# A change to a kernel

A Trainium2 kernel in raw Bass. Each change is traced through the code before it is run; then its result is given, and at the end why.

## The inputs

From the reference program:

~~~python
kernel_name = 'mk_conv_seq_d2_conv_nhwc768_r2_0c302d'
_drawn_inputs = setup_inputs
def setup_inputs(seed: int=0):
    np.random.seed(seed)
    _w = jnp.asarray
    def _rec_inputs():
        import jax
        import jax.numpy as jnp
        _gk = jax.random.key(seed)
        x = -2.692e-05 + 0.9999 * jax.random.normal(jax.random.fold_in(_gk, 1), (4, 45, 90, 384), jnp.float32)
        return x
    x = _rec_inputs()
    def _L0_conv_setup():
        import jax, jax.numpy as jnp
        import numpy as np
        NUM_BLOCKS = 8
        BLOCK = 48
        FACTOR = 1
        LAM = 0.01
        FRAC = 1.0
        SCALE = 0.02
        def _softshrink(v, lam):
            return jnp.where(v > lam, v - lam, jnp.where(v < -lam, v + lam, 0.0))
        key = jax.random.key(seed)
        k1, k2, k3, k4, k5 = jax.random.split(key, 5)
        B, H, W, C = (4, 45, 90, 384)
        x = jax.random.normal(k1, (B, H, W, C), jnp.float32)
        w1 = SCALE * jax.random.normal(k2, (2, NUM_BLOCKS, BLOCK, BLOCK * FACTOR), jnp.float32)
        b1 = SCALE * jax.random.normal(k3, (2, NUM_BLOCKS, BLOCK * FACTOR), jnp.float32)
        w2 = SCALE * jax.random.normal(k4, (2, NUM_BLOCKS, BLOCK * FACTOR, BLOCK), jnp.float32)
        b2 = SCALE * jax.random.normal(k5, (2, NUM_BLOCKS, BLOCK), jnp.float32)
        return {'x': x, 'w1': w1, 'b1': b1, 'w2': w2, 'b2': b2}
    _L0_conv_all = _L0_conv_setup()
    _L0_conv_in = {k: v for k, v in _L0_conv_all.items() if k in ('w1', 'b1', 'w2', 'b2')}
    del _L0_conv_all
    def _L1_conv_setup():
        import jax, jax.numpy as jnp
        import numpy as np
        NUM_BLOCKS = 8
        SPARSITY = 0.01
        HARD_FRAC = 1.0
        HSF = 1
        SCALE = 0.02
        def _softshrink(v, lam):
            return jnp.sign(v) * jnp.maximum(jnp.abs(v) - lam, 0.0)
        key = jax.random.key(seed)
        ks = jax.random.split(key, 5)
        B, H, W, C = (4, 45, 90, 384)
        nb, bs = (NUM_BLOCKS, C // NUM_BLOCKS)
        x = jax.random.normal(ks[0], (B, H, W, C), jnp.float32)
        w1 = SCALE * jax.random.normal(ks[1], (2, nb, bs, bs * HSF), jnp.float32)
        b1 = SCALE * jax.random.normal(ks[2], (2, nb, bs * HSF), jnp.float32)
        w2 = SCALE * jax.random.normal(ks[3], (2, nb, bs * HSF, bs), jnp.float32)
        b2 = SCALE * jax.random.normal(ks[4], (2, nb, bs), jnp.float32)
        return {'x': x, 'w1': w1, 'b1': b1, 'w2': w2, 'b2': b2}
    _L1_conv_all = _L1_conv_setup()
    _L1_conv_in = {k: v for k, v in _L1_conv_all.items() if k in ('w1', 'b1', 'w2', 'b2')}
    del _L1_conv_all
    return {'x': x, 'L0_conv_w1': _L0_conv_in['w1'], 'L0_conv_b1': _L0_conv_in['b1'], 'L0_conv_w2': _L0_conv_in['w2'], 'L0_conv_b2': _L0_conv_in['b2'], 'L1_conv_w1': _L1_conv_in['w1'], 'L1_conv_b1': _L1_conv_in['b1'], 'L1_conv_w2': _L1_conv_in['w2'], 'L1_conv_b2': _L1_conv_in['b2']}
def setup_inputs(seed=0):
    import zlib
    import numpy as np
    out = dict(_drawn_inputs(seed))
    spreads = {}
    factors = {'L0_conv_w1': 8.0,
     'L0_conv_b1': 8.0,
     'L0_conv_w2': 8.0,
     'L0_conv_b2': 8.0,
     'L1_conv_w1': 4.64,
     'L1_conv_b1': 8.0,
     'L1_conv_w2': 3.845,
     'L1_conv_b2': 3.753}
    for name, (base, spread) in spreads.items():
        noise = np.random.default_rng([zlib.crc32(name.encode()), seed]).standard_normal(out[name].shape)
        drawn = base * np.exp(spread * noise) if base else spread * noise
        out[name] = jnp.asarray(drawn.astype(out[name].dtype))
    for name, factor in factors.items():
        out[name] = (out[name] * factor).astype(out[name].dtype)
    return out
~~~

## The kernel

This version passes the check below. Parts that the changes do not touch are left out, as marked.

~~~python
from contextlib import ExitStack
import numpy as np
import concourse.bass as bass
from concourse import mybir
F32 = mybir.dt.float32
F32R = mybir.dt.float32r
ALU = mybir.AluOpType
ACT = mybir.ActivationFunctionType
B, H, W, C = 4, 45, 90, 384
KW = (H // 2 + 1)
KWP = KW + 1
BS = 48
NBLK = C // BS
LAM = 0.01
HH = H // 2 + 1
T2 = 64
PR = T2 + H
SUBS = 2
ITERS = B // SUBS
STEPK = 4
# ... lines 21 to 31 stand in the diff
    norm = 1 / np.sqrt(H * W)
    live = (kw < KW)
    parts = {}
    def put(name, rows):
        full = np.zeros((128, rows.shape[1]))
# ... lines 37 to 52 left out
    both = np.zeros((PR, 2 * H))
# ... lines 54 to 57 left out
        rows = np.stack([np.cos(aw.T) * weight[:, None], sign * np.sin(aw.T) * weight[:, None]], 1).reshape(2 * KWP, W)
        put(name, np.concatenate([rows, rows], 0))
    put("ident", np.eye(128))
    sign = np.ones((128, 1))
    sign[BS:2 * BS] = -1
    put("sign", sign)
    at, where = 0, {}
    for name, a in parts.items():
# ... lines 66 to 71 stand in the diff
        sb = lambda name, shape, dt=F32: ctx.enter_context(nc.sbuf_tensor(name, shape, dt))
        sem = lambda name: ctx.enter_context(nc.semaphore(name))
        scr_f = [nc.dram_tensor(f"scr_f{s}", (H, 2 * KWP, C), F32, kind="Internal").ap() for s in range(SUBS)]
        scr_i = [[nc.dram_tensor(f"scr_i{l}{s}", (2, 2 * KWP, (HH, H)[l], C), F32, kind="Internal").ap()
                  for s in range(SUBS)] for l in range(2)]
        img = [sb(f"img{s}", [128, H, C]) for s in range(SUBS)]
        cst = sb("cst", [128, const.shape[1]])
        K = {n: cst[:, a:a + m] for n, (a, m) in where.items()}
        iw_hi = {n: sb(f"{n}_hi", [128, W], F32R) for n in ("w_pos", "w_neg", "w_one")}
# ... lines 81 to 96 stand in the diff
        img_clr = [sem(f"img{s}_cleared") for s in range(SUBS)]
        ps_clr, wfix = sem("psum_cleared"), sem("weights_cleared")
# ... lines 99 to 105 stand in the diff
                                               "b_act", "b_dve", "c_act", "c_dve", "d_clip", "d_ss", "t_act", "t_dve",
# ... lines 107 to 131 stand in the diff
            return [2 * j, 2 * j + 1][: H - 2 * j]
        def dve_copy(dst, src):
            return nc.vector.tensor_copy(dst, src)
        def dve_relu(dst, src):
            return nc.vector.tensor_scalar(dst, src, 0.0, None, ALU.max)
        def dve_mid(dve, l, s, it):
            m, nb = mid[l], (2, 4)[l]
            def d_ss(n):
                for q in range(nb):
                    dve.wait_ge(m["d_clip"], n * nb + q + 1)
# ... lines 142 to 149 left out
            def e_lo(n):
                for q in range(nb):
                    dve.wait_ge(m["e_hi"], n * nb + q + 1)
                    rows = (T2 + 2 * HH, 2 * H)[l]
                    nc.vector.tensor_tensor(et[0:rows, q % 2, 1, :], ps[0:rows, 4 + q, 0:C],
                                            et[0:rows, q % 2, 0, :].bitcast(F32), ALU.subtract).then_inc(m["e_lo"], 1)
            def first(i):
                n = mid_count(it, s, i)
                for q in range(1, nb, 2):
                    a_copy(dve, dve_copy, l, n, q, "a_dve")
                for q in range(1, nb, 2):
                    b_copy(dve, dve_copy, l, n, q, "b_dve")
                for q in range(1, nb, 2):
                    c_relu(dve, dve_relu, l, n, q, "c_dve")
            def rest(i):
                n = mid_count(it, s, i)
                d_ss(n)
# ... lines 167 to 173 stand in the diff
                d_ss(o)
                for q in range(1, nb, 2):
                    b_copy(dve, dve_copy, l, n, q, "b_dve")
                for q in range(1, nb, 2):
                    t_copy(dve, dve_copy, l, o, q, "t_dve")
                for q in range(1, nb, 2):
# ... lines 180 to 194 stand in the diff
                nc.vector.tensor_copy(dst, src).then_inc(fw_dve, 1)
        def a_copy(eng, copy, l, n, q, done):
            nb = (2, 4)[l]
            eng.wait_ge(mid[l]["a_mm"], n * nb + q + 1)
            if l == 0:
                dst, src = z[0:PR, q, 0:C], ps[0:PR, q, 0:C]
            else:
                dst = z[0:PR, q // 2, :].rearrange("p (b r c) -> p b r c", r=2, c=BS)[:, :, q % 2, :]
                src = ps[0:PR, q, 0:C].rearrange("p (b c) -> p b c", c=BS)
            copy(dst, src).then_inc(mid[l][done], 1)
        def b_copy(eng, copy, l, n, q, done):
            nb = (2, 4)[l]
            eng.wait_ge(mid[l]["b_mm"], n * nb + q + 1)
            pair, b0, bank = (q, 0, 2 + q) if l == 0 else (q // 2, 4 * (q % 2), q)
            dst = xt[0:2 * BS, b0:b0 + 4, pair * 2 * H:(pair + 1) * 2 * H].rearrange("p b (k m) -> p b k m", k=2)
            src = ps[0:2 * BS, bank, :].rearrange("p (b k m) -> p b k m", b=4, k=2)[:, :, :, 0:H]
            copy(dst, src).then_inc(mid[l][done], 1)
        def c_relu(eng, relu, l, n, q, done):
            nb = (2, 4)[l]
            eng.wait_ge(mid[l]["c_mm"], n * nb + q + 1)
            dst = o1[0:2 * BS, 2 * q:2 * q + 2, :].rearrange("p b n -> p (b n)")
            relu(dst, ps[0:2 * BS, q, 0:2 * NM]).then_inc(mid[l][done], 1)
        def t_copy(eng, copy, l, n, q, done):
            nb = (2, 4)[l]
            eng.wait_ge(mid[l]["t_mm"], n * nb + q + 1)
            if l == 0:
                dst, src = spec[0:PR, q, :], ps[0:PR, 6 + q, 0:C]
            else:
                dst = spec[0:PR, q, :].rearrange("p (b c) -> p b c", c=BS)
                src = ps[0:PR, 4 + q, :].rearrange("p (b c) -> p b c", c=T2)[:, :, 0:BS]
            copy(dst, src).then_inc(mid[l][done], 1)
        def act_copy(dst, src):
# ... lines 227 to 329 stand in the diff
            clears += [(grow[T2:128, :, :], 0.0), (jring[2 * BS:128, :, :].bitcast(F32), 0.0), (ss[:, :, :, :], 0.0),
                       (xt[2 * BS:2 * BS + 1, :, :], 1.0), (o1[2 * BS:2 * BS + 1, :, :], 1.0)]
            for n, (t, v) in enumerate(clears):
                nc.gpsimd.memset(t, v).then_inc(wfix, 1)
                pool.wait_ge(wfix, n + 1)
# ... lines 335 to 364 stand in the diff
            act.wait_ge(wfix, 4)
            n = 2 * BS
            for t, a, b in ((w1[0], l0_w1, l0_b1), (w2[0], l0_w2, l0_b2)):
                for j in range(2):
# ... lines 369 to 371 left out
            for t, a, b in ((w1[1], l1_w1, l1_b1), (w2[1], l1_w2, l1_b2)):
                for i in range(2):
                    for o in range(2):
                        act.dma_start(t[i * BS:(i + 1) * BS, :, o * BS:(o + 1) * BS],
                                      a[i ^ o].rearrange("n i o -> i n o")).then_inc(w_ld, 16)
                for o in range(2):
# ... lines 378 to 390 stand in the diff
            for k in range(NXC):
                nc.vector.memset(img[0][T2:128, k * XCH:(k + 1) * XCH, :], 0.0).then_inc(img_clr[0], 1)
            dve.wait_ge(c_ld, 16)
            for n in iw_hi:
                nc.vector.tensor_copy(iw_hi[n][:, :], K[n]).then_inc(w_ok, 1)
            dve.wait_ge(w_ld, 16 * 18)
            dve.wait_ge(w_ok, 3)
            for n in iw_hi:
                nc.vector.tensor_tensor(iw_lo[n][:, :], K[n], iw_hi[n][:, :].bitcast(F32), ALU.subtract).then_inc(w_ok, 1)
            for t in (w1[1], w2[1]):
                v = t[0:2 * BS, :, 0:BS]
                nc.vector.tensor_scalar(v, v, K["sign"][0:2 * BS, :], None, ALU.mult).then_inc(w_ok, 1)
            for t in w2:
# ... lines 404 to 421 stand in the diff
                                y, p = img[s][0:W, hs[0]:hs[1] + 1:hs[1] - hs[0], :], ps[0:W, bank:bank + 2, 0:C]
                            nc.vector.tensor_tensor(y, p, y, ALU.add).then_inc(iw_add, 1)
        @block.tensor
        def _(pe):
            mm = nc.tensor.matmul
# ... lines 427 to 475 stand in the diff
                            last = mm(ps[t * T2:t * T2 + H, q, 0:C], K[name], grow[:, 2 * pair + t, :], start=True, stop=True)
                        last.then_inc(m["a_mm"], 1)
                def b_transpose(n):
                    for q in range(nb):
                        pair, b0, bank = (q, 0, 2 + q) if l == 0 else (q // 2, 4 * (q % 2), q)
                        if l == 0:
                            pe.wait_ge(m[("a_act", "a_dve")[q]], n + 1)
                        elif q % 2 == 0:
                            pe.wait_ge(m["a_act"], n * 2 + pair + 1)
# ... lines 485 to 488 left out
                        last.then_inc(m["b_mm"], 1)
                def c_block(n):
                    pe.wait_ge(m["b_act"], (n + 1) * half)
                    pe.wait_ge(m["b_dve"], (n + 1) * half)
                    for q in range(nb):
# ... lines 494 to 503 stand in the diff
                                last = mm(ps[0:2 * BS, 4 + q, r * NM:(r + 1) * NM], w2[0][:, 2 * q + r, :], o1[:, 2 * q + r, :], start=True, stop=True)
                            else:
                                for t in range(2):
                                    last = mm(ps[t * T2:t * T2 + BS, 4 + q, r * NM:(r + 1) * NM],
                                              w2[1][:, 2 * q + t, r * BS:(r + 1) * BS], o1[:, 2 * q + t, :], start=True, stop=True)
                        last.then_inc(m["d_mm"], 1)
                def t_transpose(n):
                    pe.wait_ge(m["d_ss"], (n + 1) * nb)
                    for q in range(nb):
                        rows, wide, bank = (2 * BS, 2 * BS, 6 + q) if l == 0 else (T2 + BS, 128, 4 + q)
                        for b in range(4):
                            modes = ss[0:rows, b, 2 * q:2 * q + 2, :].rearrange("p k m -> p (k m)")[:, 0:PR]
                            last = nc.tensor.transpose(ps[0:PR, bank, b * wide:b * wide + rows], modes, K["ident"][0:rows, 0:rows])
                        last.then_inc(m["t_mm"], 1)
                def e_h(n):
                    for q in range(nb):
                        eng = ("t_act", "t_dve")[q % 2]
                        pe.wait_ge(m[eng], n * half + q // 2 + 1)
                        if l == 0:
                            for t in range(2):
                                last = mm(ps[t * T2:t * T2 + 2 * HH, 4 + q, 0:C], K[("u0_lo", "u0_hi")[t]][0:PR, :],
                                          spec[0:PR, q, :], start=True, stop=True)
# ... lines 526 to 570 stand in the diff
    from concourse.bass_utils import run_bass_kernel_spmd
    nc = bacc.Bacc("TRN2", target_bir_lowering=False, num_devices=1)
    const, where = constants()
    arrays, args = {}, []
# ... lines 575 to 578 left out
    for name, a in arrays.items():
        args.append(nc.dram_tensor(name, a.shape, mybir.dt.from_np(a.dtype), kind="ExternalInput").ap())
# ... lines 581 to 584 left out
~~~

## The check

Each version is built for the chip and then run in the instruction-level simulator with its race detector on. The run must end, and the outputs must be finite and agree with the reference within bounds. A version can fail by a data race, a semaphore race, a deadlock, NaN or inf, wrong values, a read of memory that it has not written, or a refusal by the build. The simulator fills memory that was never written with NaN and refuses most reads of bytes that still belong to an earlier tile.

## Change 1, to the kernel above

~~~diff
--- before.py
+++ after.py
@@ -21,11 +21,10 @@
 STEPS = KWP // STEPK
 NM = STEPK * H
 HP = (H + 1) // 2
-FCH = 3
+FCH = 2
 NFC = -(-HP // FCH)
 XCH = 9
 NXC = H // XCH
-NCONST = {}
 def constants():
     w, kw = np.arange(W), np.arange(KWP)
     h, kh = np.arange(H), np.arange(H)
@@ -66,6 +65,67 @@
         where[name] = (at, a.shape[1])
         at += a.shape[1]
     return np.concatenate(list(parts.values()), 1).astype(np.float32), where
+class Ring:
+    def __init__(self, slots, uses):
+        self.uses, self.total, self.count = uses, [0] * slots, {}
+        for phase, (n, adds) in uses.items():
+            for c, add in enumerate(adds):
+                self.total[c % n] += add
+                self.count[phase, c] = self.total[c % n]
+    def slot(self, phase, c):
+        return c % self.uses[phase][0]
+    def landed(self, it, phase, c):
+        return it * self.total[self.slot(phase, c)] + self.count[phase, c]
+    def vacant(self, it, phase, c):
+        before = self.count[phase, c] - self.uses[phase][1][c]
+        return it * self.total[self.slot(phase, c)] + before if before else None
+    def ended(self, it, phase):
+        n, adds = self.uses[phase]
+        last = {c % n: c for c in range(len(adds))}
+        return [(k, self.landed(it, phase, c)) for k, c in last.items()]
+def schedule():
+    order = []
+    def groups(kind, l, s):
+        n = 4 if kind == "fwd" else 2
+        return [(kind, l, s, tuple(range(j, min(j + n, HP)))) for j in range(0, HP, n)]
+    def plain(gs):
+        for g in gs:
+            half[0] ^= 1
+            order.append(g + (half[0],))
+    half = [1]
+    def middle(l, s, light, start, late=(), g0=None, j0=None):
+        light = list(light)
+        def gap(i, h):
+            if i >= start and light:
+                order.append(light.pop(0) + (h,))
+        for i in range(STEPS):
+            order.append(("a", l, s, i))
+            if i == 0 and j0:
+                order.append(("j0",) + j0)
+            gap(i, 1)
+            order.append(("b", l, s, i))
+            if i:
+                order.append(("d", l, s, i - 1))
+            order.append(("c", l, s, i))
+            if i:
+                order.append(("t", l, s, i - 1))
+            gap(i, 0)
+            if i:
+                order.append(("e", l, s, i - 1))
+        half[0] = 0
+        plain(light + list(late))
+        if g0:
+            order.append(("g0",) + g0)
+        order.extend((k, l, s, STEPS - 1) for k in "dte")
+    plain(groups("fwd", 0, 0))
+    order.append(("g0", 0, 0))
+    middle(0, 0, groups("fwd", 0, 1), 0, g0=(0, 1))
+    middle(0, 1, groups("inv", 0, 0), 1, groups("fwd", 1, 0), g0=(1, 0), j0=(0, 0))
+    middle(1, 0, groups("inv", 0, 1), 1, groups("fwd", 1, 1), g0=(1, 1), j0=(0, 1))
+    middle(1, 1, groups("inv", 1, 0), 1, j0=(1, 0))
+    order.append(("j0", 1, 1))
+    plain(groups("inv", 1, 1))
+    return order
 def spectral_layers(nc, x, l0_w1, l0_b1, l0_w2, l0_b2, l1_w1, l1_b1, l1_w2, l1_b2, const, out, where):
     ctx = ExitStack()
     with ctx:
@@ -81,16 +141,19 @@
         iw_lo = {n: sb(f"{n}_lo", [128, W], F32R) for n in ("w_pos", "w_neg", "w_one")}
         w1 = [sb("w1_0", [2 * BS + 1, NBLK // 2, 2 * BS]), sb("w1_1", [2 * BS + 1, NBLK, 2 * BS])]
         w2 = [sb("w2_0", [2 * BS + 1, NBLK // 2, 2 * BS]), sb("w2_1", [2 * BS + 1, NBLK, 2 * BS])]
-        jring = sb("jring", [128, 6, C], F32R)
-        grow = sb("grow", [128, STEPK, C])
-        z = sb("z", [128, 2, 2 * C])
+        fring = sb("fring", [128, 2, FCH, C])
+        jring = sb("jring", [128, 2, 2, C], F32R)
+        with nc.sbuf_tensor("grow", [128, STEPK, C], F32) as grow, nc.sbuf_tensor("z", [128, 2, 2 * C], F32) as z:
+            pass
+        jmore = sb("jmore", [128, 4, 2, C], F32R)
+        zf = z[:, :, :].rearrange("p k (j c) -> p k j c", c=C)
+        fslots = [fring[:, 0], fring[:, 1], zf[:, 0], zf[:, 1]]
+        jslots = [jring[:, 0], jring[:, 1]] + [jmore[:, k] for k in range(4)]
         xt = sb("xt", [2 * BS + 1, NBLK, NM])
         o1 = sb("o1", [2 * BS + 1, NBLK, NM])
+        clip = sb("clip", [112, 2, 2 * NM])
         ss = sb("ss", [112, 4, STEPK * 2, T2])
-        late = sb("late", [128, 4 * 2 * NM + STEPK * C])
-        fring = late[:, 0:2 * FCH * C].rearrange("p (k j c) -> p k j c", k=2, j=FCH)
-        clip = late[:, 0:4 * 2 * NM].rearrange("p (q n) -> p q n", q=4)
-        spec = late[:, 4 * 2 * NM:].rearrange("p (k c) -> p k c", k=STEPK)
+        spec = sb("spec", [128, STEPK, C])
         et = sb("et", [128, 2, 2, C], F32R)
         ps = ctx.enter_context(nc.psum_tensor("ps", [128, 8, 512], F32))
         c_ld, w_ld, w_ok = sem("const_loaded"), sem("weights_loaded"), sem("weights_ready")
@@ -99,7 +162,7 @@
         x_ld = [[sem(f"x{s}_{k}_loaded") for k in range(NXC)] for s in range(SUBS)]
         y_st = [[sem(f"y{s}_{k}_stored") for k in range(NXC)] for s in range(SUBS)]
         fw_mm, fw_act, fw_dve = sem("fw_product"), sem("fw_copied_act"), sem("fw_copied_dve")
-        f_st = [sem(f"f_slot{k}_stored") for k in range(2)]
+        f_st = [sem(f"f_slot{k}_stored") for k in range(4)]
         mid = []
         for l in range(2):
             m = {n: sem(f"l{l}_{n}") for n in ("a_mm", "b_mm", "c_mm", "d_mm", "t_mm", "e_mm", "a_act", "a_dve",
@@ -107,25 +170,19 @@
                                                "e_hi", "e_lo", "g_ld")}
             m["e_st"] = [sem(f"l{l}_e_slot{k}_stored") for k in range(2)]
             mid.append(m)
-        j_ld = [[sem(f"j{l}_slot{k}_loaded") for k in range((2, 3)[l])] for l in range(2)]
+        j_ld = [sem(f"j_slot{k}_loaded") for k in range(6)]
         iw_mm, iw_add = sem("iw_product"), sem("iw_added")
-        JS, JH, JC = (2, 3), (3, 2), (-(-HH // 3), -(-H // 2))
-        uses = lambda l, k: len(range(k, JC[l], JS[l]))
-        jobs_of = lambda l, c: (min(3 * c + 3, HP) if l == 0 else c + 1)
-        def phases():
-            for l in range(2):
-                for kind in ("fwd", "mid", "inv"):
-                    for s in range(SUBS):
-                        yield kind, l, s
+        f_adds = [32] * (NFC - 1) + [16]
+        f_ring = Ring(4, {(0, 0): (4, f_adds), (0, 1): (2, f_adds), (1, 0): (4, f_adds), (1, 1): (4, f_adds)})
+        JC = (-(-HH // 2), HP)
+        j_ring = Ring(6, {(0, 0): (2, [16] * JC[0]), (0, 1): (2, [16] * JC[0]),
+                          (1, 0): (2, [16] * JC[1]), (1, 1): (6, [16] * JC[1])})
+        jobs_of = lambda l, c: min(2 * c + 2, HP) if l == 0 else c + 1
+        order = schedule()
         def fw_count(it, l, s):
             return (it * 2 + l) * SUBS + s
         def mid_count(it, s, i):
             return (it * SUBS + s) * STEPS + i
-        def skewed(eng, first, rest, both):
-            first(0)
-            with eng.Fori(1, STEPS) as i:
-                both(i)
-            rest(STEPS - 1)
         def inv_rows(l, j):
             if l == 0:
                 return [j, H - j] if j else [0]
@@ -167,7 +224,7 @@
                 for q in range(1, nb, 2):
                     t_copy(dve, dve_copy, l, n, q, "t_dve")
                 e_lo(n)
-            def both(i):
+            def both(i, second):
                 n, o = mid_count(it, s, i), mid_count(it, s, i - 1)
                 for q in range(1, nb, 2):
                     a_copy(dve, dve_copy, l, n, q, "a_dve")
@@ -180,15 +237,13 @@
                     c_relu(dve, dve_relu, l, n, q, "c_dve")
                 e_lo(o)
             skewed(dve, first, rest, both)
-        def copy_fwd(eng, j, ph):
-            c = j // FCH
+        def copy_fwd(eng, it, l, s, j, half):
+            ph, c = fw_count(it, l, s), j // FCH
             rows = T2 + 2 * KWP if 2 * j + 1 < H else 2 * KWP
-            if c >= 2:
-                eng.wait_ge(f_st[c % 2], 32 * (ph * (NFC // 2) + c // 2))
-            else:
-                eng.wait_ge(f_st[c % 2], 32 * (ph * (NFC // 2)))
+            if f_ring.vacant(it, (l, s), c) is not None:
+                eng.wait_ge(f_st[f_ring.slot((l, s), c)], f_ring.vacant(it, (l, s), c))
             eng.wait_ge(fw_mm, ph * HP + j + 1)
-            dst, src = fring[0:rows, c % 2, j % FCH, :], ps[0:rows, j % 8, 0:C]
+            dst, src = fslots[f_ring.slot((l, s), c)][0:rows, j % FCH, :], ps[0:rows, 4 * half + j % 4, 0:C]
             if j % 2 == 0:
                 nc.scalar.activation(dst, src, ACT.Copy).then_inc(fw_act, 1)
             else:
@@ -227,103 +282,79 @@
             return nc.scalar.activation(dst, src, ACT.Copy)
         def act_relu(dst, src):
             return nc.scalar.activation(dst, src, ACT.Relu)
-        def act_mid(act, l, s, it):
-            m, nb = mid[l], (2, 4)[l]
-            ph_b = fw_count(it, l, SUBS - 1)
-            def d_clip(n):
-                for k in range(2):
-                    act.wait_ge(f_st[k], (ph_b + 1) * 32 * NFC // 2)
-                for q in range(nb):
-                    act.wait_ge(m["d_mm"], n * nb + q + 1)
-                    rows = (2 * BS, T2 + BS)[l]
-                    act_relu(clip[0:rows, q, :], ps[0:rows, 4 + q, 0:2 * NM]).then_inc(m["d_clip"], 1)
-            def e_hi(n):
-                for q in range(nb):
-                    act.wait_ge(m["e_mm"], n * nb + q + 1)
-                    if l == 0:
-                        act.wait_ge(m["e_st"][q % 2], 32 * n)
-                    else:
-                        act.wait_ge(m["e_st"][q % 2], 32 * n + 16 * (q // 2))
-                    rows = (T2 + 2 * HH, 2 * H)[l]
-                    act_copy(et[0:rows, q % 2, 0, :], ps[0:rows, 4 + q, 0:C]).then_inc(m["e_hi"], 1)
-            def first(i):
-                n = mid_count(it, s, i)
-                for q in range(0, nb, 2):
-                    a_copy(act, act_copy, l, n, q, "a_act")
-                for q in range(0, nb, 2):
-                    b_copy(act, act_copy, l, n, q, "b_act")
-                for q in range(0, nb, 2):
-                    c_relu(act, act_relu, l, n, q, "c_act")
-            def rest(i):
-                n = mid_count(it, s, i)
-                d_clip(n)
-                for q in range(0, nb, 2):
-                    t_copy(act, act_copy, l, n, q, "t_act")
-                e_hi(n)
-            def both(i):
-                n, o = mid_count(it, s, i), mid_count(it, s, i - 1)
-                for q in range(0, nb, 2):
-                    a_copy(act, act_copy, l, n, q, "a_act")
-                d_clip(o)
-                for q in range(0, nb, 2):
-                    b_copy(act, act_copy, l, n, q, "b_act")
-                for q in range(0, nb, 2):
-                    t_copy(act, act_copy, l, o, q, "t_act")
-                for q in range(0, nb, 2):
-                    c_relu(act, act_relu, l, n, q, "c_act")
-                e_hi(o)
-            skewed(act, first, rest, both)
+        def stage_copies(eng, kind, copy, relu, l, n, parity):
+            name = "act" if parity == 0 else "dve"
+            for q in range(parity, (2, 4)[l], 2):
+                if kind == "a":
+                    a_copy(eng, copy, l, n, q, "a_" + name)
+                elif kind == "b":
+                    b_copy(eng, copy, l, n, q, "b_" + name)
+                elif kind == "c":
+                    c_relu(eng, relu, l, n, q, "c_" + name)
+                elif kind == "t":
+                    t_copy(eng, copy, l, n, q, "t_" + name)
         block = ctx.enter_context(nc.Block())
         @block.sync
         def _(sp):
-            def load_x(b, s, k):
-                sp.dma_start(img[s][0:W, k * XCH:(k + 1) * XCH, :],
-                             x[b, k * XCH:(k + 1) * XCH].rearrange("h w c -> w h c")).then_inc(x_ld[s][k], 16)
-            for s in range(SUBS):
-                for k in range(NXC):
-                    sp.wait_ge(img_clr[s], k + 1)
-                    load_x(s, s, k)
-            for it in range(ITERS):
-                for kind, l, s in phases():
+            def load_g(it, l, s, i):
+                rows = scr_f[s].rearrange("h (e k) c -> (h e) k c", e=2)
+                sp.dma_start(grow[0:2 * H, :, :], rows[:, i * STEPK:(i + 1) * STEPK, :]).then_inc(mid[l]["g_ld"], 16)
+            def load_j(it, l, s, c):
+                rows = scr_i[l][s].rearrange("e q h c -> (e q) h c")
+                h0, h1 = 2 * c, min(2 * c + 2, (HH, H)[l])
+                k = j_ring.slot((l, s), c)
+                sp.dma_start(jslots[k][0:4 * KWP, 0:h1 - h0, :].bitcast(F32), rows[:, h0:h1, :]).then_inc(j_ld[k], 16)
+            with sp.Fori(0, ITERS) as it:
+                for kind, l, s, *what in order:
+                    m, nb, ph = mid[l], (2, 4)[l], fw_count(it, l, s)
+                    if kind == "g0":
+                        for k, n in f_ring.ended(it, (l, s)):
+                            sp.wait_ge(f_st[k], n)
+                        if (l, s) == (0, 1):
+                            sp.wait_ge(m["a_mm"], (mid_count(it, 0, 0) + STEPS) * nb)
+                        load_g(it, l, s, 0)
+                    if kind == "a" and what[0] + 1 < STEPS:
+                        sp.wait_ge(m["a_mm"], (mid_count(it, s, what[0]) + 1) * nb)
+                        load_g(it, l, s, what[0] + 1)
+                    if kind == "e":
+                        i = what[0]
+                        for q in range(nb):
+                            sp.wait_ge(m["e_lo"], mid_count(it, s, i) * nb + q + 1)
+                            if l == 0:
+                                for t in range(2):
+                                    kk = STEPK * i + 2 * q + t
+                                    dst = scr_i[0][s][:, 2 * kk:2 * kk + 2].rearrange("e u h c -> (u h) e c")
+                                    sp.dma_start(dst, et[t * T2:t * T2 + 2 * HH, q % 2, :, :].bitcast(F32)).then_inc(m["e_st"][q % 2], 16)
+                            else:
+                                kk = STEPK * i + q
+                                dst = scr_i[1][s][:, 2 * kk:2 * kk + 2].rearrange("e u h c -> (u h) e c")
+                                sp.dma_start(dst, et[0:2 * H, q % 2, :, :].bitcast(F32)).then_inc(m["e_st"][q % 2], 16)
                     if kind == "fwd":
-                        ph = fw_count(it, l, s)
-                        for c in range(NFC):
+                        jobs = what[0]
+                        for c in range(jobs[0] // FCH, jobs[-1] // FCH + 1):
                             j0, j1 = c * FCH, min((c + 1) * FCH, HP)
                             sp.wait_ge(fw_act, ph * 12 + (j1 + 1) // 2)
-                            sp.wait_ge(fw_dve, ph * 11 + j1 // 2)
+                            if j1 - j0 == FCH:
+                                sp.wait_ge(fw_dve, ph * 11 + j1 // 2)
+                            k = f_ring.slot((l, s), c)
                             for t in range(2):
                                 n = len(range(2 * j0 + t, min(2 * j1, H), 2))
-                                dst = scr_f[s][2 * j0 + t:2 * j0 + t + 2 * n - 1:2].rearrange("h q c -> q h c")
-                                sp.dma_start(dst, fring[t * T2:t * T2 + 2 * KWP, c % 2, 0:n, :]).then_inc(f_st[c % 2], 16)
-                    if kind == "mid":
-                        m = mid[l]
-                        for i in range(STEPS):
-                            n = (it * SUBS + s) * STEPS + i
-                            nb = (2, 4)[l]
-                            for q in range(nb):
-                                sp.wait_ge(m["e_lo"], n * nb + q + 1)
-                                if l == 0:
-                                    for t in range(2):
-                                        kk = STEPK * i + 2 * q + t
-                                        dst = scr_i[0][s][:, 2 * kk:2 * kk + 2].rearrange("e u h c -> (u h) e c")
-                                        sp.dma_start(dst, et[t * T2:t * T2 + 2 * HH, q % 2, :, :].bitcast(F32)).then_inc(m["e_st"][q % 2], 16)
-                                else:
-                                    kk = STEPK * i + q
-                                    dst = scr_i[1][s][:, 2 * kk:2 * kk + 2].rearrange("e u h c -> (u h) e c")
-                                    sp.dma_start(dst, et[0:2 * H, q % 2, :, :].bitcast(F32)).then_inc(m["e_st"][q % 2], 16)
-                    if kind == "inv" and l == 1:
-                        ph = fw_count(it, l, s)
-                        for k in range(NXC + 1):
-                            if k < NXC:
-                                sp.wait_ge(iw_add, ph * HP + min(-(-(k + 1) * XCH // 2), HP))
-                                sp.dma_start(out[it * SUBS + s, k * XCH:(k + 1) * XCH].rearrange("h w c -> w h c"),
-                                             img[s][0:W, k * XCH:(k + 1) * XCH, :]).then_inc(y_st[s][k], 16)
-                            if k > 0 and it + 1 < ITERS:
-                                sp.wait_ge(y_st[s][k - 1], 16 * (it + 1))
-                                load_x((it + 1) * SUBS + s, s, k - 1)
-            for s in range(SUBS):
-                for k in range(NXC):
-                    sp.wait_ge(y_st[s][k], 16 * ITERS)
+                                if n:
+                                    dst = scr_f[s][2 * j0 + t:2 * j0 + t + 2 * n - 1:2].rearrange("h q c -> q h c")
+                                    sp.dma_start(dst, fslots[k][t * T2:t * T2 + 2 * KWP, 0:n, :]).then_inc(f_st[k], 16)
+                    if kind == "j0":
+                        for k in range(2):
+                            sp.wait_ge(m["e_st"][k], (mid_count(it, s, 0) + STEPS) * 32)
+                        if (l, s) != (0, 0):
+                            sp.wait_ge(iw_mm, ph * HP)
+                        for c in range(j_ring.uses[l, s][0]):
+                            load_j(it, l, s, c)
+                    if kind == "inv":
+                        R, jobs = j_ring.uses[l, s][0], what[0]
+                        for c in range(R, JC[l]):
+                            if jobs[0] < jobs_of(l, c - R) <= jobs[-1] + 1:
+                                sp.wait_ge(iw_mm, ph * HP + jobs_of(l, c - R))
+                                load_j(it, l, s, c)
         @block.gpsimd
         def _(pool):
             clears = [(t[:, :, :], 0.0) for t in (w1[0], w1[1], w2[0], w2[1])]
@@ -335,30 +366,27 @@
             for k in range(NXC):
                 nc.gpsimd.memset(img[1][T2:128, k * XCH:(k + 1) * XCH, :], 0.0).then_inc(img_clr[1], 1)
                 pool.wait_ge(img_clr[1], k + 1)
+            def load_x(b, s, k):
+                pool.dma_start(img[s][0:W, k * XCH:(k + 1) * XCH, :],
+                               x[b, k * XCH:(k + 1) * XCH].rearrange("h w c -> w h c")).then_inc(x_ld[s][k], 16)
+            for s in range(SUBS):
+                for k in range(NXC):
+                    pool.wait_ge(img_clr[s], k + 1)
+                    load_x(s, s, k)
             for it in range(ITERS):
-                for kind, l, s in phases():
-                    ph = fw_count(it, l, s)
-                    if kind == "mid":
-                        m, nb = mid[l], (2, 4)[l]
-                        for k in range(2):
-                            pool.wait_ge(f_st[k], (ph + 1) * 32 * NFC // 2)
-                        rows = scr_f[s].rearrange("h (e k) c -> (h e) k c", e=2)
-                        for i in range(STEPS):
-                            pool.wait_ge(m["a_mm"], mid_count(it, s, i) * nb)
-                            pool.dma_start(grow[0:2 * H, :, :], rows[:, i * STEPK:(i + 1) * STEPK, :]).then_inc(m["g_ld"], 16)
-                    if kind == "inv":
-                        for k in range(2):
-                            pool.wait_ge(mid[l]["e_st"][k], (mid_count(it, s, 0) + STEPS) * (32, 32)[l])
-                        rows = scr_i[l][s].rearrange("e q h c -> (e q) h c")
-                        for c in range(JC[l]):
-                            h0, h1 = c * JH[l], min((c + 1) * JH[l], (HH, H)[l])
-                            if c < JS[l]:
-                                pool.wait_ge(iw_mm, ph * HP)
-                            else:
-                                pool.wait_ge(iw_mm, ph * HP + jobs_of(l, c - JS[l]))
-                            k = c % JS[l]
-                            pool.dma_start(jring[0:4 * KWP, k * JH[l]:k * JH[l] + h1 - h0, :].bitcast(F32),
-                                           rows[:, h0:h1, :]).then_inc(j_ld[l][k], 16)
+                for s in range(SUBS):
+                    ph = fw_count(it, 1, s)
+                    for k in range(NXC + 1):
+                        if k < NXC:
+                            pool.wait_ge(iw_add, ph * HP + min(-(-(k + 1) * XCH // 2), HP))
+                            pool.dma_start(out[it * SUBS + s, k * XCH:(k + 1) * XCH].rearrange("h w c -> w h c"),
+                                           img[s][0:W, k * XCH:(k + 1) * XCH, :]).then_inc(y_st[s][k], 16)
+                        if k > 0 and it + 1 < ITERS:
+                            pool.wait_ge(y_st[s][k - 1], 16 * (it + 1))
+                            load_x((it + 1) * SUBS + s, s, k - 1)
+            for s in range(SUBS):
+                for k in range(NXC):
+                    pool.wait_ge(y_st[s][k], 16 * ITERS)
         @block.scalar
         def _(act):
             act.dma_start(cst[:, :], const).then_inc(c_ld, 16)
@@ -378,13 +406,27 @@
                     act.dma_start(t[n:n + 1, :, o * BS:(o + 1) * BS], b[o:o + 1]).then_inc(w_ld, 16)
             act.wait_ge(ps_clr, 1)
             with act.Fori(0, ITERS) as it:
-                for kind, l, s in phases():
-                    ph = fw_count(it, l, s)
+                for kind, l, s, *what in order:
+                    m, nb = mid[l], (2, 4)[l]
                     if kind == "fwd":
-                        for j in range(0, HP, 2):
-                            copy_fwd(act, j, ph)
-                    if kind == "mid":
-                        act_mid(act, l, s, it)
+                        for j in what[0][::2]:
+                            copy_fwd(act, it, l, s, j, what[1])
+                    if kind in ("a", "b", "c", "t"):
+                        stage_copies(act, kind, act_copy, act_relu, l, mid_count(it, s, what[0]), 0)
+                    if kind == "d":
+                        n, rows = mid_count(it, s, what[0]), (2 * BS, T2 + BS)[l]
+                        for q in range(nb):
+                            if q >= 2:
+                                act.wait_ge(m["d_ss"], n * nb + q - 1)
+                            act.wait_ge(m["d_mm"], n * nb + q + 1)
+                            act_relu(clip[0:rows, q % 2, :], ps[0:rows, 4 + q, 0:2 * NM]).then_inc(m["d_clip"], 1)
+                    if kind == "e":
+                        n, rows = mid_count(it, s, what[0]), (T2 + 2 * HH, 2 * H)[l]
+                        for q in range(nb):
+                            act.wait_ge(m["e_mm"], n * nb + q + 1)
+                            if (s, what[0]) != (0, 0) or q >= 2:
+                                act.wait_ge(m["e_st"][q % 2], 32 * n + 16 * (q // 2))
+                            act_copy(et[0:rows, q % 2, 0, :], ps[0:rows, 4 + q, 0:C]).then_inc(m["e_hi"], 1)
         @block.vector
         def _(dve):
             nc.vector.memset(ps[:, :, :], 0.0).then_inc(ps_clr, 1)
@@ -404,18 +446,35 @@
                 v = t[2 * BS:2 * BS + 1, :, :]
                 nc.vector.tensor_scalar(v, v, LAM, None, ALU.add).then_inc(w_ok, 1)
             with dve.Fori(0, ITERS) as it:
-                for kind, l, s in phases():
-                    ph = fw_count(it, l, s)
+                for kind, l, s, *what in order:
+                    m, nb, ph = mid[l], (2, 4)[l], fw_count(it, l, s)
                     if kind == "fwd":
-                        for j in range(1, HP, 2):
-                            copy_fwd(dve, j, ph)
-                    if kind == "mid":
-                        dve_mid(dve, l, s, it)
+                        for j in what[0][1::2]:
+                            copy_fwd(dve, it, l, s, j, what[1])
+                    if kind in ("a", "b", "c", "t"):
+                        stage_copies(dve, kind, dve_copy, dve_relu, l, mid_count(it, s, what[0]), 1)
+                    if kind == "d":
+                        n, rows = mid_count(it, s, what[0]), (2 * BS, T2 + BS)[l]
+                        for q in range(nb):
+                            dve.wait_ge(m["d_clip"], n * nb + q + 1)
+                            for r in range(2):
+                                part = slice(r * NM, (r + 1) * NM)
+                                dst = ss[0:rows, 2 * q + r, 0:STEPK, 0:H] if l == 0 else ss[0:rows, q, r:2 * STEPK:2, 0:H]
+                                last = nc.vector.scalar_tensor_tensor(
+                                    out=dst, in0=clip[0:rows, q % 2, part].rearrange("p (k m) -> p k m", m=H), scalar=2 * LAM,
+                                    in1=ps[0:rows, 4 + q, part].rearrange("p (k m) -> p k m", m=H), op0=ALU.min, op1=ALU.subtract)
+                            last.then_inc(m["d_ss"], 1)
+                    if kind == "e":
+                        n, rows = mid_count(it, s, what[0]), (T2 + 2 * HH, 2 * H)[l]
+                        for q in range(nb):
+                            dve.wait_ge(m["e_hi"], n * nb + q + 1)
+                            nc.vector.tensor_tensor(et[0:rows, q % 2, 1, :], ps[0:rows, 4 + q, 0:C],
+                                                    et[0:rows, q % 2, 0, :].bitcast(F32), ALU.subtract).then_inc(m["e_lo"], 1)
                     if kind == "inv":
-                        for j in range(HP):
+                        for j in what[0]:
                             dve.wait_ge(iw_mm, ph * HP + j + 1)
                             hs = inv_rows(l, j)
-                            bank = 2 * (j % 4)
+                            bank = 4 * what[1] + 2 * (j % 2)
                             if len(hs) == 1:
                                 y, p = img[s][0:W, hs[0], :], ps[0:W, bank, 0:C]
                             else:
@@ -427,49 +486,48 @@
             pe.wait_ge(c_ld, 16)
             pe.wait_ge(ps_clr, 1)
             pe.wait_ge(wfix, 9)
-            def fwd(l, s, it):
+            tenant = [None, None]
+            def vacate(half):
+                for sem_, n in tenant[half] or []:
+                    pe.wait_ge(sem_, n)
+            def fwd(l, s, it, jobs, half):
                 ph = fw_count(it, l, s)
-                for j in range(HP):
+                vacate(half)
+                for j in jobs:
                     for k in range(NXC):
                         if l == 0 and 2 * j <= k * XCH < 2 * j + 2:
                             pe.wait_ge(x_ld[s][k], 16 * (it + 1))
-                    if j >= 8:
-                        if j % 2 == 0:
-                            pe.wait_ge(fw_act, ph * 12 + (j - 8) // 2 + 1)
-                        else:
-                            pe.wait_ge(fw_dve, ph * 11 + (j - 8) // 2 + 1)
+                    if l == 1 and j == 0:
+                        pe.wait_ge(iw_add, (ph - 1) * HP if s else ph * HP - HP)
                     for t in range(2):
                         h = 2 * j + t
                         if h < H:
-                            last = mm(ps[t * T2:t * T2 + 2 * KWP, j % 8, 0:C], K["w_fwd"], img[s][:, h, :], start=True, stop=True)
+                            last = mm(ps[t * T2:t * T2 + 2 * KWP, 4 * half + j % 4, 0:C], K["w_fwd"], img[s][:, h, :], start=True, stop=True)
                     last.then_inc(fw_mm, 1)
-            def inv(l, s, it):
+                tenant[half] = [(fw_act, ph * 12 + jobs[-1] // 2 + 1)]
+                if len(jobs) > 1:
+                    tenant[half].append((fw_dve, ph * 11 + (jobs[-1] + 1) // 2))
+            def inv(l, s, it, jobs, half):
                 ph = fw_count(it, l, s)
-                if (l, s) == (0, 0):
-                    pe.wait_ge(w_ok, 10)
-                for j in range(HP):
-                    c, at = (j // 3, j % 3) if l == 0 else (j, 0)
-                    k = c % JS[l]
+                vacate(half)
+                for j in jobs:
+                    c, at = (j // 2, j % 2) if l == 0 else (j, 0)
+                    k = j_ring.slot((l, s), c)
                     if at == 0:
-                        before = it * SUBS + s
-                        pe.wait_ge(j_ld[l][k], 16 * (before * uses(l, k) + c // JS[l] + 1))
-                    if j >= 4:
-                        pe.wait_ge(iw_add, ph * HP + j - 3)
-                    elif s == 1:
-                        pe.wait_ge(iw_add, ph * HP + min(j - 2, 0))
+                        pe.wait_ge(j_ld[k], j_ring.landed(it, (l, s), c))
                     for t, _h in enumerate(inv_rows(l, j)):
                         n = ("w_pos", "w_neg")[t] if l == 0 else "w_one"
-                        row = jring[:, k * JH[l] + (at if l == 0 else t), :]
-                        mm(ps[0:W, 2 * (j % 4) + t, 0:C], iw_hi[n][:, :], row, start=True, stop=False)
-                        last = mm(ps[0:W, 2 * (j % 4) + t, 0:C], iw_lo[n][:, :], row, start=False, stop=True)
+                        bank, row = 4 * half + 2 * (j % 2) + t, jslots[k][:, at if l == 0 else t, :]
+                        mm(ps[0:W, bank, 0:C], iw_hi[n][:, :], row, start=True, stop=False)
+                        last = mm(ps[0:W, bank, 0:C], iw_lo[n][:, :], row, start=False, stop=True)
                     last.then_inc(iw_mm, 1)
-            def middle(l, s, it):
+                tenant[half] = [(iw_add, ph * HP + jobs[-1] + 1)]
+            def stage(kind, l, s, it, i):
                 m, nb = mid[l], (2, 4)[l]
                 half = nb // 2
                 def a_h(n):
                     pe.wait_ge(m["g_ld"], 16 * (n + 1))
-                    pe.wait_ge(m["c_act"], n * half)
-                    pe.wait_ge(m["c_dve"], n * half)
+                    vacate(0)
                     for q in range(nb):
                         pair, name = (q, "h_cas") if l == 0 else (q // 2, ("h_re", "h_im")[q % 2])
                         for t in range(2):
@@ -494,10 +552,11 @@
                         for b in range(2):
                             last = mm(ps[0:2 * BS, q, b * NM:(b + 1) * NM], w1[l][:, 2 * q + b, :], xt[:, 2 * q + b, :], start=True, stop=True)
                         last.then_inc(m["c_mm"], 1)
+                    tenant[0] = [(m["c_act"], (n + 1) * half), (m["c_dve"], (n + 1) * half)]
                 def d_block(n):
                     pe.wait_ge(m["c_act"], (n + 1) * half)
                     pe.wait_ge(m["c_dve"], (n + 1) * half)
-                    pe.wait_ge(m["e_lo"], n * nb)
+                    vacate(1)
                     for q in range(nb):
                         for r in range(2):
                             if l == 0:
@@ -526,45 +585,19 @@
                         else:
                             last = mm(ps[0:2 * H, 4 + q, 0:C], K["u1"][0:PR, :], spec[0:PR, q, :], start=True, stop=True)
                         last.then_inc(m["e_mm"], 1)
-                def first(i):
-                    n = mid_count(it, s, i)
-                    a_h(n)
-                    b_transpose(n)
-                    c_block(n)
-                def rest(i):
-                    n = mid_count(it, s, i)
-                    d_block(n)
-                    t_transpose(n)
-                    e_h(n)
-                def both(i):
-                    n, o = mid_count(it, s, i), mid_count(it, s, i - 1)
-                    a_h(n)
-                    d_block(o)
-                    b_transpose(n)
-                    t_transpose(o)
-                    c_block(n)
-                    e_h(o)
-                skewed(pe, first, rest, both)
+                    tenant[1] = [(m["e_lo"], (n + 1) * nb)]
+                {"a": a_h, "b": b_transpose, "c": c_block, "d": d_block, "t": t_transpose, "e": e_h}[kind](mid_count(it, s, i))
             with pe.Fori(0, ITERS) as it:
-                for kind, l, s in phases():
-                    ph = fw_count(it, l, s)
+                for n, (kind, l, s, *what) in enumerate(order):
                     if kind == "fwd":
-                        pe.wait_ge(iw_add, (it * 2 + l) * SUBS * HP)
-                        if s == 1:
-                            pe.wait_ge(fw_act, ph * 12)
-                            pe.wait_ge(fw_dve, ph * 11)
-                        fwd(l, s, it)
-                    if kind == "mid":
-                        if s == 0:
-                            pe.wait_ge(fw_act, (ph + 2) * 12)
-                            pe.wait_ge(fw_dve, (ph + 2) * 11)
-                        if l == 0 and s == 0:
+                        fwd(l, s, it, *what)
+                    elif kind == "inv":
+                        inv(l, s, it, *what)
+                    elif kind in "abcdte":
+                        if kind == "c" and l == 0 and s == 0 and what[0] == 0:
                             pe.wait_ge(w_ok, 10)
-                        middle(l, s, it)
-                    if kind == "inv":
-                        if s == 0:
-                            pe.wait_ge(mid[l]["e_lo"], (it * SUBS + SUBS) * STEPS * (2, 4)[l])
-                        inv(l, s, it)
+                        stage(kind, l, s, it, *what)
+                pe.wait_ge(iw_add, (fw_count(it, 1, 1) + 1) * HP)
     return nc
 def kernel(**inputs):
     import concourse.bacc as bacc
~~~

### Trace

1. Hunks in order.
- `FCH` goes from 3 to 2. `NCONST` is removed.
- `Ring` (counts per slot) and `schedule()` (one global order) are added.
- SBUF: `fring` and a 4-slot `jring` are separate tensors. `grow` and `z` are allocated and released, then `jmore` is allocated. `fslots` adds two slots in `z`, and `jslots` adds four in `jmore`. `clip` has two slots, and `spec` stands alone.
- Semaphores: four `f_st`, six `j_ld`.
- `copy_fwd` uses ring slots and bank `4*half+j%4`.
- The Activation and Vector streams are rewritten as stages in `order`.
- SP now does the grow, j, f and e transfers. Pool does image loads and stores.
- PE uses `tenant`/`vacate` for bank halves 0-3 and 4-7.

2. Sizes. H=45, HP=23, KWP=24, STEPS=6, NM=180, PR=109, NFC=12. SBUF per partition removed: 11904 (`late`) + 9216 = 21120. Added: 6144+6144+2880+6144 = 21312. `jmore` needs 4·2·384·4 = 12288, exactly `grow` 6144 plus `z` 6144. The whole: images 138240, weights 9216, grow and z 12288, xt and o1 11520, ss 8192, et 6144, iw 2160, new set 21312, constants about 764·4 = 3056. That gives 212128 against about 212,800 usable. Some constant widths are inferred from use, since their lines are left out, but it fits by several hundred bytes.

3. Do the f ring counts hold? Chunks 0..10 add 32. Chunk 11 has `n`=0 for t=1, so it adds 16, as `f_adds` says. (0,0) with four slots: slot 0 holds c=0,4,8 for 96, slot 3 holds c=3,7,11 for 80. (0,1) c=0 has `before`=96 on slot 0 and waits for it. At it=1, (0,0) c=0 waits for nothing, but SP waited `f_ring.ended` before `g0` of (1,1), and that load fed PE and everything after. Ordered.

4. Does `z` as an f slot collide with stage a/b? (0,1) runs inside middle(0,0) but uses only slots 0 and 1. (1,0) and (1,1) are `late` groups, after the last `b`, and their copies wait on `fw_mm` from later PE matmuls, which complete in order. The next middle's a-copies follow `g0`, which waits for all four slots. Closed.

5. `grow` reuse. `g0` for (0,1) comes when its forward groups ended long before, so those do not order it after a(5); `sp.wait_ge(m["a_mm"], ...)` does, and is present. For (1,0) and (1,1) the forward groups follow a(5) on PE. Within a middle, load i+1 waits for a_mm of i.

6. PSUM halves. At step i: a(half 0), light(half 1), b, d(half 1), c, t, light(half 0), e. Each of a, d, fwd and inv calls `vacate`. After c the tenant is `c_act`/`c_dve`, after e it is `e_lo`. Forward jobs 4..7 use banks 4·half+0..3. Inverse jobs use `4*half+2*(j%2)+t`. The tail starts on half 1, whose tenant is e(4), and d(5) vacates it again. PE ends the loop body with a wait for all `iw_add`. No conflict appears.

7. `clip` with two slots: q≥2 waits `d_ss` ≥ n·nb+q-1, which is q-2 finished. For q<2, d_mm follows t of the earlier step on PE, which waited for all `d_ss`. `et` without a wait at (s, step) = (0,0): SP's `j0` waits for the other layer's stores, the inverse groups behind it wait for `j_ld`, and e(0) follows on PE. Ordered.

8. The j ring: l=0, group (0,1) loads c=2 after two products. l=1, R=2, group (0,1) loads c=2 and 3, group (20,21) loads c=22. (1,1), R=6: c=6 after job 0, c=22 after job 16. Each chunk is loaded once. The first loads wait `ph*HP`, and (0,0) is covered by PE's final wait. For `img`, forward (1,0) waits for 23(4it+1) adds, inverse (0,0) complete. No cycle shows.

9. New operand of the inverse product: `row = jslots[k][:, at if l == 0 else t, :]` spans all 128 partitions, against `iw_hi[n][:, :]` of 128. The load writes only `jslots[k][0:4 * KWP, ...]`, partitions 0..95. Who writes 96..127?
- For `jring`, the clear `jring[2 * BS:128, :, :]` does.
- `jmore` slots 0 and 1 lie on `grow`, whose `grow[T2:128, :, :]` is cleared, so those rows are zero.
- `jmore` slots 2 and 3 lie on `z`. The writers of `z` are `a_copy`, rows `0:PR` = 0..108, and `copy_fwd`, rows up to `T2 + 2 * KWP` = 112, that is 0..111. Rows 112..127 have no writer.

10. Could another clear cover them? The Pool list is four weights plus grow, jring, ss, xt and o1: nine, matching `pe.wait_ge(wfix, 9)`. Vector clears `ps` and `img[0]`, and Pool clears `img[1]`. None names `z` or `jmore`. Stage b reads `z` only over rows the a stage fills, as far as printed (its inner lines are left out), so earlier code had no need of a clear.

11. Follow it: it=0, inverse (1,1), c=4 goes to slot 4 = `jmore[:, 2]`, on `z`. Job 4 multiplies rows 112..127, filled with NaN, by weights that are zero there. Zero times NaN is NaN, and the sum over partitions spreads it through all 90 by 384 outputs. `tensor_tensor(y, p, y, ALU.add)` puts it in `img[1]` rows 8 and 9, which go to `out`. If the allocator placed `jmore` elsewhere, its upper rows would be unwritten too, so the result is the same.

12. Weighing: orders, banks and counts close. The unwritten partitions are met on every schedule at job 4 of the last inverse phase in the first iteration. Nothing earlier fails. The forecast is NaN coming out of that product. A report naming the never-written read is the second candidate.

Verdict before the run: it produces NaN or inf (chance of passing: 6 in 100).

### Result

The version read memory that it had not written, or went out of bounds.

~~~text
RuntimeError: Attempt to read data for sbuf tensor jmore (id: 23) accessed memory that's potentially conflicting with
  - grow (line 146, 
~~~

## Trying a fix

The message, cut inside its list, says that a read of `jmore` met bytes of `grow`, the tensor of line 146. `jslots[2]` is `jmore[:, 0]`, laid on `grow`. `load_j` writes partitions 0..95, but `row` in `inv` takes all 128, so at job 2 of inverse (1, 1) partitions 96..127 still belong to the clear `grow[T2:128, :, :]`. Step 9 accepted those zeros. Slots 4 and 5 add unwritten rows on `z`. The line `jmore = sb(...)` set this off. The same slip returns in `a_h`: in the second pass `grow` is loaded in 0..89 and read in all 128, while 90..95 belong to `jmore`. A clear through either name would take the bytes from the other, so each product must read only its loaded rows: 96 and 90.

~~~diff
--- before.py
+++ after.py
@@ -518,7 +518,7 @@
                     for t, _h in enumerate(inv_rows(l, j)):
                         n = ("w_pos", "w_neg")[t] if l == 0 else "w_one"
-                        bank, row = 4 * half + 2 * (j % 2) + t, jslots[k][:, at if l == 0 else t, :]
-                        mm(ps[0:W, bank, 0:C], iw_hi[n][:, :], row, start=True, stop=False)
-                        last = mm(ps[0:W, bank, 0:C], iw_lo[n][:, :], row, start=False, stop=True)
+                        bank, row = 4 * half + 2 * (j % 2) + t, jslots[k][0:4 * KWP, at if l == 0 else t, :]
+                        mm(ps[0:W, bank, 0:C], iw_hi[n][0:4 * KWP, :], row, start=True, stop=False)
+                        last = mm(ps[0:W, bank, 0:C], iw_lo[n][0:4 * KWP, :], row, start=False, stop=True)
                     last.then_inc(iw_mm, 1)
                 tenant[half] = [(iw_add, ph * HP + jobs[-1] + 1)]
@@ -532,5 +532,5 @@
                         pair, name = (q, "h_cas") if l == 0 else (q // 2, ("h_re", "h_im")[q % 2])
                         for t in range(2):
-                            last = mm(ps[t * T2:t * T2 + H, q, 0:C], K[name], grow[:, 2 * pair + t, :], start=True, stop=True)
+                            last = mm(ps[t * T2:t * T2 + H, q, 0:C], K[name][0:2 * H, :], grow[0:2 * H, 2 * pair + t, :], start=True, stop=True)
                         last.then_inc(m["a_mm"], 1)
                 def b_transpose(n):
~~~

Inverse products now read the 96 partitions that `load_j` writes, and stage a reads the 90 that `load_g` writes, so neither name meets the other's bytes. The inverse weights have 96 rows of data; that the stage a constants end at row 90 is likely, since their lines are left out. No space, count or wait changes. The remaining risk is a fault in the second pass over the shared bytes, which the first stop hid; the ordering through PE's final wait makes that less likely. Chance of passing: 84 in 100.

The patched version passed the check.

The pass confirms that both narrowed reads together meet no foreign or unwritten bytes over the two passes; neither hunk was tested alone, and the version was not run on a chip. The patch cures the fault and gives up nothing. That the stage a constants end at row 90 was a guess. "must read only its loaded rows" is too strong: clearing the rest anew in each pass, before the reads, would also serve.

## Why change 1 failed

The rule comes from the message and the check: most reads through one tensor of bytes last written as another are refused. Before the change `jring`, `grow` and `z` were separate tensors that nothing overlapped; `jring` and `grow` had their upper partitions cleared once under their own names, so reading all 128 was allowed.

The half on `z` carries a second rule: a product must not read memory that was never written. Its rows 112..127 have no writer under any name.

On a chip the `grow` half holds zeros there and the weights are zero, so it does no harm. The `z` half holds leftover bits, harmful only if they encode NaN or inf; not run.

The trace in hindsight. The forecast was not met: NaN was predicted, and the run stopped at a refused read. Steps 9 and 10 kept only rows 112..127 on `z` as a fault and so passed over the half on `grow`, where the run stopped. Step 12 named a report only as second candidate, and one of a never-written read, not of bytes that belong to another tensor.

Step 9 is false where it closes the `grow` half with "is cleared, so those rows are zero": the bytes are zero but belong to `grow`. It also lets rows 96..111 of the half on `z` pass because `z` was written there, which does not count for `jmore` either. Step 12 is false in "Nothing earlier fails": job 2, on slot 2, comes before job 4. Step 1 is false in "a 4-slot `jring`": `jslots` takes two slots from `jring`, of two rows each, and the other four from `jmore`; nothing later rests on that count. The NaN of step 11 was never reached. Step 5 ordered the loads of `grow` but did not ask which rows stage a reads once `jmore` has been loaded over them.

Step 2 used constant widths from left-out lines; the run got past allocation, which settles the space doubt. The unwritten rows 112..127 on `z` were a real second fault, and the patched version no longer reads them.

To carry over. When a new tensor takes over the bytes of released ones, check that every partition an instruction reads of it is written under the new name before the read; a clear made under the old name does not count for the checker. Where both names stay in use over a loop, check the old name's reads in the next pass too.
